# A change to a kernel

A Trainium2 kernel in raw Bass. Each change is traced through the code before it is run; then its result is given, and at the end why.

## The inputs

From the reference program:

~~~python
kernel_name = 'mk_xattn_ffn_d1_seqx_r4_1e1269'
~~~

The reference program's inputs, by name, type and shape:

~~~text
x: float32 [4, 512, 512]
ctx_512: float32 [4, 512, 128]
L0_xattn_W0: float32 [8, 128, 64]
L0_xattn_a_self0: float32 [8, 64]
L0_xattn_a_neigh0: float32 [8, 64]
L0_xattn_b0: float32 [8, 64]
L0_xattn_W1: float32 [8, 512, 64]
L0_xattn_a_self1: float32 [8, 64]
L0_xattn_a_neigh1: float32 [8, 64]
L0_xattn_b1: float32 [8, 64]
L0_ffn_gate_up_proj: float32 [4, 512, 1024]
L0_ffn_down_proj: float32 [4, 512, 512]
~~~

## The kernel

This version passes the check below. Parts that the changes do not touch are left out, as marked.

~~~python
from contextlib import ExitStack
import concourse.bass as bass
from concourse import mybir
F32 = mybir.dt.float32
F32R = mybir.dt.float32r
BF16 = mybir.dt.bfloat16
I32 = mybir.dt.int32
U32 = mybir.dt.uint32
ALU = mybir.AluOpType
ACT = mybir.ActivationFunctionType
AX = mybir.AxisListType
RMAX = bass.bass_isa.ReduceOp.max
RSUM = bass.bass_isa.ReduceOp.add
P = 128
RING = 9
HEXP = 4
Q = 32
YB = 3
WARM = 28
HI, LO = 0, 1
TERMS = ((HI, HI), (HI, LO), (LO, HI))
LN_EPS = 1e-5
MASK = 1e10
ROUNDINGS = 2.0 ** -20
UNDERFLOW = 110.0
GENERAL_SIGNALS = (
# ... lines 27 to 34 left out
class General:
    def __init__(self, nc, gen, sems, bank, dram, sizes):
        self.nc, self.t, self.s, self.bank, self.dram = nc, gen, sems, bank, dram
        self.B, self.N, self.D, self.F_IN, self.H, self.FO, self.E, self.KC, self.DI = sizes
        self.loads = (4, self.KC + 3)
    def layer_no(self, b, layer):
        return b * 2 + layer
    def head_no(self, b, layer, h):
        return b * (2 * self.H) + h + layer * self.H
    def unit(self, b, layer, h, e):
        return b * (2 * self.H * self.E) + h * self.E + (layer * self.H * self.E + e)
    def chunk_no(self, b, layer, c):
        return b * (1 + self.KC) + layer + c
    def sync(self, sp):
        t, s, d, B, E, KC, H = self.t, self.s, self.dram, self.B, self.E, self.KC, self.H
# ... lines 50 to 88 left out
        t, s, B, E, nc = self.t, self.s, self.B, self.E, self.nc
# ... lines 90 to 104 left out
        t, s, B, E, KC, H, nc, bank = self.t, self.s, self.B, self.E, self.KC, self.H, self.nc, self.bank
# ... lines 106 to 154 left out
    def vector(self, dve):
        t, s, B, E, KC, H, FO = self.t, self.s, self.B, self.E, self.KC, self.H, self.FO
        nc, bank, unit = self.nc, self.bank, self.unit
# ... lines 158 to 161 left out
            def adj(e):
                return (t["x"][:, e, :].rearrange("p (g r) -> p g r", r=E),
                        t["mask"][:, e, :, :].rearrange("p r g -> p g r"), s["adj"])
# ... lines 165 to 226 left out
        with dve.Fori(0, E) as g:
            def free():
                dve.wait_ge(s["turned"], 1 + g * KC + B * (1 + KC))
# ... lines 230 to 240 left out
            for b in range(B):
                dve.wait_ge(s["down"], 1 + g * B + (b + 1))
                nc.vector.tensor_tensor(t["x"][:, b, :], t["x"][:, b, :], bank[3][:, :], ALU.add)\
                    .then_inc(s["out"], 1)
    def tensor(self, pe):
        t, s, B, E, KC, H, FO, DI = self.t, self.s, self.B, self.E, self.KC, self.H, self.FO, self.DI
        nc, bank = self.nc, self.bank
# ... lines 248 to 319 left out
def build(nc, x, ctx, W0, a_self0, a_neigh0, b0, W1, a_self1, a_neigh1, b1, gate_up, down, out,
          ctx_t, W0_t, W1_t, b0_t, b1_t, gate_up_t, down_t):
    B, N, D = x.shape
    F_IN = ctx.shape[2]
    H, _, FO = W0.shape
    E = gate_up.shape[0]
    KC = D // P
    DI = down.shape[1]
# ... lines 328 to 330 left out
    out_rows = out.rearrange("b (g e) d -> b e g d", e=E)
    ctx_rows = ctx.rearrange("b (g t) f -> b g t f", t=E)
    y_table = [nc.dram_tensor(f"y_table{b}", [N, D], F32).ap() for b in range(B)]
    f_table = [nc.dram_tensor(f"f_table{b}", [N, 1], U32).ap() for b in range(B)]
    y_rows = [table.rearrange("(g t) d -> t g d", t=E) for table in y_table]
    f_rows = [table.rearrange("(g e) o -> g (e o)", e=E) for table in f_table]
    with ExitStack() as stack:
        def sem(name):
            return stack.enter_context(nc.semaphore(name))
        def sb_in(where):
            return lambda name, shape, dt=F32: where.enter_context(nc.sbuf_tensor(name, shape, dt))
        main = ExitStack()
        sb = sb_in(main)
        x_sb = sb("x_sb", [P, B, E, D])
        acts = sb("acts", [P, 2, KC, 2, D], F32R)
        wide = sb("wide", [P, KC, 2, D], F32R)
        ring = sb("ring", [P, RING, 2, 2 * D], F32R)
# ... lines 348 to 388 left out
        inner_parts = wide
# ... lines 390 to 395 left out
        BEFORE_WIDE = B * E * D + 4 * KC * D
        BEFORE_CTX = BEFORE_WIDE + 2 * KC * D + 4 * RING * D
# ... lines 398 to 445 left out
            "down": gsb("gen_down", [P, KC, D]),
            "xn": gsb("gen_xn", [P, B, D]),
            "silu": gsb("gen_silu", [P, D]),
            "inner": gsb("gen_inner", [P, KC, B * P]),
        }
        bank = [stack.enter_context(nc.psum_tensor(f"bank{i}", [P, 512], F32)) for i in range(8)]
        Z_BANK = (0, 1, 2, 3, 4, 5, 6, 1, 4, 7, 6, 0, 4, 6, 3, 7)
        Y_BANK = (7, 0, 2, 3, 5, 1, 2, 3, 7, 5, 0, 1, 2, 6, 5, 0)
        XN_BANK = (4, 3, 3, 3, 2, 5, 3, 4)
        GATE_BANK = (4, 7, 5, 6, 2, 5, 2, 3, 3, 2, 7, 4, 6, 3, 3, 7)
        UP_BANK = (1, 2, 0, 0, 6, 0, 6, 0, 0, 6, 2, 0, 5, 6, 0, 1)
        IN_BANK = (6, 1, 1, 3)
        DOWN_BANK = (4, 7, 1, 7, 4, 7, 5, 1, 7, 1, 4, 2, 5, 4, 6, 3)
        SURE_BANK = 0
        x_loaded = [sem(f"x_loaded{b}") for b in range(B)]
        ctx_loaded = [sem(f"ctx_loaded{b}") for b in range(B)]
        w_loaded = [sem(f"w_loaded{f}") for f in range(3)]
        w0_first = sem("w0_first")
        b0_loaded = sem("b0_loaded")
        b0_made = sem("b0_made")
        b1_loaded = sem("b1_loaded")
        ring_loaded = [sem(f"ring_loaded{s}") for s in range(RING)]
        y_stored = [sem(f"y_stored{t}") for t in range(E)]
        f_stored = [sem(f"f_stored{b}") for b in range(B)]
        ff_loaded = [[sem(f"ff_loaded{b}_{v}") for v in range(2)] for b in range(B)]
        gathered = [[sem(f"gathered{b}_{v}") for v in range(2)] for b in range(B)]
        again_loaded = sem("again_loaded")
        out_stored = sem("out_stored")
# ... lines 474 to 503 left out
        xn_made = sem("xn_made")
# ... lines 505 to 508 left out
        xnT_lo = sem("xnT_lo")
        gate_done = sem("gate_done")
        up_done = sem("up_done")
        silu_made = sem("silu_made")
        in_made = sem("in_made")
        in_hi = sem("in_hi")
        first_in_lo = sem("first_in_lo")
        in_lo = sem("in_lo")
        in_lo_dve = sem("in_lo_dve")
        in_read = sem("in_read")
        in_turned = sem("in_turned")
        down_done = sem("down_done")
        out_made = sem("out_made")
        small_made = sem("small_made")
        all_made = sem("all_made")
        bound_step = sem("bound_step")
        sure_made = sem("sure_made")
        sure_counted = sem("sure_counted")
        flag_made = sem("flag_made")
        W1_v = W1.rearrange("h (c p) o -> p c h o", p=P)
        GU_v = gate_up.rearrange("e (k p) d -> e p k d", p=P)
        DN_v = down.rearrange("e (i p) d -> e p i d", p=P)
        FIRST_KINDS = (("G", 0), ("G", 1), ("G", 2), ("G", 3), ("D", 0), ("D", 1))
        KINDS = (("G", 0), ("G", 1), ("D", 0), ("G", 2), ("G", 3), ("D", 1))
        PER_E = len(KINDS)
        def kind_of(r):
            return (KINDS if r >= PER_E else FIRST_KINDS)[r % PER_E]
        def gu_ring(e, c):
            return PER_E * e + (KINDS if e else FIRST_KINDS).index(("G", c))
        def dn_ring(e, j):
            return PER_E * e + (KINDS if e else FIRST_KINDS).index(("D", j))
        R_LO_DVE = (1, 5, 6, 7, 8, 9, 10, 11, 12, 13, 14, 15, 16, 17, 18, 19, 20, 21, 22, 23)
        H_LO_DVE = (0, 1, 2, 3, 9, 10, 12, 13, 14, 15)
        IN_LO_DVE = (4, 5, 6, 7, 8, 9, 10, 11)
        BELOW_DVE = (0, 2)
        def wait_r_lo(engine, r):
            if r in R_LO_DVE:
                engine.wait_ge(r_lo_dve, R_LO_DVE.index(r) + 1)
            else:
                engine.wait_ge(r_lo, r + 1 - sum(g < r for g in R_LO_DVE))
        def wait_h_lo(engine, n):
            if n in H_LO_DVE:
                engine.wait_ge(h_lo, H_LO_DVE.index(n) + 1)
            else:
                engine.wait_ge(h_lo_pool, n + 1 - sum(g < n for g in H_LO_DVE))
        def wait_in_lo(engine, n):
            if n in IN_LO_DVE:
                engine.wait_ge(in_lo_dve, IN_LO_DVE.index(n) + 1)
            else:
                engine.wait_ge(in_lo, n - KC + 1 - sum(g < n for g in IN_LO_DVE))
        gen_sems = {name: sem("gen_" + name) for name in GENERAL_SIGNALS}
        general = General(nc, gen, gen_sems, bank, dict(
            x=x_rows, ctx=ctx_rows, W0=W0, a_self0=a_self0, a_neigh0=a_neigh0, b0=b0, W1=W1_v, a_self1=a_self1,
            a_neigh1=a_neigh1, b1=b1, gate_up=GU_v, down=DN_v, out=out), (B, N, D, F_IN, H, FO, E, KC, DI))
        def unless_sure(engine, program):
            engine.wait_ge(flag_made, 1)
            n_sure = engine.value_load(flag[0:1, 0:1])
            with engine.If(n_sure < B * N):
                engine.wait_ge(out_stored, 16 * B * E)
                program(engine)
        def unless_sure_hinted(engine, program, mark):
            engine.wait_ge(flag_made, 1)
            n_sure = engine.value_load(flag[0:1, 0:1])
            name = f"general_{nc.next_id()}"
            engine.br_lt(n_sure, B * N, on_true=name + "_run", on_false=name + "_end").branch_hint(mark)
            with nc.body(name + "_run", valid_engines=[engine.engine]):
                engine.wait_ge(out_stored, 16 * B * E)
                program(engine)
                engine.br(name + "_end")
            nc.switch_bb(name + "_end")
        block = stack.enter_context(nc.Block(no_gpsimd_drain=True))
        @block.sync
        def _(sp):
            def load_ctx(b):
                sp.dma_start(ctxT[:, b, :], ctx_t[b]).then_inc(ctx_loaded[b], 16)
            def load_b1(_):
                sp.dma_start(b1_rows[:, :], b1_t).then_inc(b1_loaded, 16)
            def load_w(f):
                sp.dma_start(wide_raw[:, 2 * f - 2:2 * f, LO, :], W1_t[f - 1]).then_inc(w_loaded[f], 16)
            def load_x(b):
                sp.dma_start(x_sb[:, b, :, :], x_rows[b]).then_inc(x_loaded[b], 16)
            def load_r(r):
                if r >= RING:
                    e, (kind, c) = (r - RING) // PER_E, kind_of(r - RING)
                    if kind == "G":
                        sp.wait_ge(up_done, KC * e + (c + 1 if e else KC))
                    elif c == 0 and e:
                        sp.wait_ge(in_read, (KC - 1) * (e - 1) + 2)
                    else:
                        sp.wait_ge(down_done, B * (e + 1))
                elif r == 6:
                    sp.wait_ge(h_done, KC * 3)
# ... lines 601 to 603 left out
                src = gate_up_t[r // PER_E, c] if kind == "G" else down_t[r // PER_E, c]
                sp.dma_start(ring_raw[:, r % RING, LO, :], src).then_inc(ring_loaded[r % RING], 16)
            def store_y(n):
                sp.wait_ge(y_made, n + 1)
                sp.dma_start(y_rows[n // E][n % E], val[:, n % E, :]).then_inc(y_stored[n % E], 16)
            def store_f(b):
                sp.wait_ge(f_made, E * (b + 1))
                sp.dma_start(f_rows[b], f_row[:, b, :]).then_inc(f_stored[b], 16)
            def move_xn(e):
                if e == 2:
                    sp.wait_ge(y_done, E * B)
                else:
                    sp.wait_ge(up_done, 2 * KC)
                sp.wait_ge(xn_blocked, B * (e - 1))
                for i in range(P // Q):
                    for q in range(P // Q):
                        src = blocks[Q * i:Q * (i + 1), :, :, :].rearrange("r (k q) b t -> r k q (b t)", q=P // Q)
                        sp.dma_start(acts_raw[Q * q:Q * (q + 1), (e - 1) % 2, :, LO, i * P:(i + 1) * P],
                                     src[:, :, q, :]).then_inc(xn_moved[e - 2], 16)
            def store_out(e, b):
                sp.wait_ge(out_made, B * e + b + 1)
                sp.dma_start(out_rows[b, e], x_sb[:, b, e, :]).then_inc(out_stored, 16)
            def again_ctx():
                for t in range(E):
                    sp.wait_ge(y_stored[t], 16 * B)
                sp.dma_start(val[:, :, :].rearrange("p b (t f) -> p b t f", t=E),
                             ctx_rows.rearrange("b g t f -> g b t f")).then_inc(again_loaded, 16)
            def again_w():
                sp.wait_ge(small_made, 1)
                sp.wait_ge(y_made, B * E)
                sp.dma_start(val[:, 0:2, :], W1_t[0]).then_inc(again_loaded, 16)
                sp.dma_start(val[:, 2:4, :], W1_t[1]).then_inc(again_loaded, 16)
                sp.dma_start(yexp[:, 0, :], W0_t).then_inc(again_loaded, 16)
                for j, a in enumerate((a_self0, a_neigh0, a_self1, a_neigh1)):
                    sp.dma_start(a_abs[:, j, :], a).then_inc(again_loaded, 16)
            def again_x(b):
                if b == 0:
                    sp.wait_ge(small_made, 6)
                else:
                    sp.wait_ge(xstat_made, E * b)
                sp.dma_start(val[:, :, :], x_rows[b]).then_inc(again_loaded, 16)
# ... lines 645 to 710 left out
            again_x(2)
            again_x(3)
            store_out(1, 2)
            store_out(1, 3)
            store_out(2, 0)
            load_r(23)
            store_out(2, 1)
            store_out(2, 2)
            store_out(2, 3)
            store_out(3, 0)
            store_out(3, 1)
            store_out(3, 2)
            store_out(3, 3)
            unless_sure(sp, general.sync)
            sp.wait_ge(out_stored, 16 * B * E)
        @block.gpsimd
        def _(pool):
            nc.gpsimd.memset(ones[:, :], 1.0).then_inc(consts_made, 1)
            nc.gpsimd.memset(ident[:, :], 0.0).then_inc(consts_made, 1)
            nc.gpsimd.memset(minus_one[:, :], -1.0).then_inc(consts_made, 1)
            nc.gpsimd.memset(rowmax[:, :], 0.0).then_inc(consts_made, 1)
            nc.gpsimd.memset(minus_half[:, :], -0.5).then_inc(consts_made, 1)
            pool.wait_ge(consts_made, 5)
            nc.gpsimd.affine_select(out=ident[:, :], in_=ident[:, :], compare_op=ALU.not_equal, fill=1.0, base=0,
                                    pattern=[[-1, P]], channel_multiplier=1).then_inc(consts_made, 1)
            def l0_parts(n, loaded, raw, parts):
                pool.wait_ge(loaded, 16)
                nc.gpsimd.tensor_copy(parts[:, HI, :], raw).then_inc(l0_hi, 1)
                pool.wait_ge(l0_hi, n + 1)
                nc.gpsimd.tensor_tensor(parts[:, LO, :], raw, parts[:, HI, :].bitcast(F32), ALU.subtract)\
                    .then_inc(l0_lo, 1)
            def w0_parts():
                pool.wait_ge(w0_first, 16)
                l0_parts(0, w_loaded[0], W0_f[:, :], W0p)
            def ctx_parts(n, b):
                l0_parts(n, ctx_loaded[b], ctxT[:, b, :], ctxp[b])
            def r_low(r):
                pool.wait_ge(r_hi, r + 1)
                nc.gpsimd.tensor_tensor(ring[:, r % RING, LO, :], ring_raw[:, r % RING, LO, :],
                                        ring[:, r % RING, HI, :].bitcast(F32), ALU.subtract).then_inc(r_lo, 1)
            def h_low(b, c):
                n = KC * b + c
                pool.wait_ge(h_hi, n + 1)
                nc.gpsimd.tensor_tensor(hT[:, b % 2, c, LO, :], hexp[:, n % HEXP, :],
                                        hT[:, b % 2, c, HI, :].bitcast(F32), ALU.subtract).then_inc(h_lo_pool, 1)
            def follow(b, e):
                pool.wait_ge(f_stored[b], 16)
                if e >= 2:
                    pool.wait_ge(ff_loaded[b][e % 2], 16)
                nc.gpsimd.indirect_dma_start(
                    out=ff_row[:, b, e:e + 1], out_offset=None, in_=f_table[b][:, :],
                    in_offset=bass.IndirectOffsetOnAxis(ap=f_row[:, b, e:e + 1], axis=0))\
                    .then_inc(ff_loaded[b][e % 2], 16)
            def gather(b, e):
                for t in range(E):
                    pool.wait_ge(y_stored[t], 16 * (b + 1))
                pool.wait_ge(ff_loaded[b][e % 2], 16 * (e // 2 + 1))
                pool.wait_ge(row_found, E * b + e + 1)
                if e >= 2:
                    pool.wait_ge(x2stat_made, B * (e - 2) + b + 1)
                nc.gpsimd.indirect_dma_start(
                    out=x_sb[:, b, e, :], out_offset=None, in_=y_table[b][:, :],
                    in_offset=bass.IndirectOffsetOnAxis(ap=ff_row[:, b, e:e + 1], axis=0),
                    compute_op=ALU.add).then_inc(gathered[b][e % 2], 16)
            def x2_inverse(e, b):
                last = b + 1 if e == 0 else b + 2
                pool.wait_ge(x2mv_made, 2 * (B * e + last))
                nc.gpsimd.tensor_tensor(rstd[:, e, b:last], veps[:, e, b:last], minus_half[:, b:last], ALU.pow)\
                    .then_inc(rstd_made, 1)
            def inner_low(e, c):
                n = KC * e + c
                pool.wait_ge(in_hi, n + 1)
                nc.gpsimd.tensor_tensor(inner_parts[:, c, LO, :], sil[:, c, :],
                                        inner_parts[:, c, HI, :].bitcast(F32), ALU.subtract).then_inc(in_lo, 1)
            def x_inverse():
                pool.wait_ge(xmv_made, B * E + 1)
                nc.gpsimd.tensor_tensor(xrstd[:, :], xveps[:, :], minus_half[:, :], ALU.pow).then_inc(xmv_made, 1)
            def all_maxima():
                pool.wait_ge(small_made, 6)
                nc.gpsimd.partition_all_reduce(allmax[:, :], rowmax[:, :], P, RMAX).then_inc(all_made, 1)
                nc.gpsimd.partition_all_reduce(allsum[:, :], rowsum[:, :], P, RSUM).then_inc(all_made, 1)
# ... lines 792 to 808 left out
            follow(1, 1)
            pool.wait_ge(xn_made, 1)
            r_low(3)
            gather(1, 0)
# ... lines 813 to 855 left out
        def _(act):
            def w_high(f):
                act.wait_ge(w_loaded[f], 16)
                nc.scalar.mul(W1p[:, 2 * f - 2:2 * f, HI, :], wide_raw[:, 2 * f - 2:2 * f, LO, :], -1.0)\
                    .then_inc(w_hi, 1)
            def r_high(r):
                act.wait_ge(ring_loaded[r % RING], 16 * (r // RING + 1))
                nc.scalar.copy(ring[:, r % RING, HI, :], ring_raw[:, r % RING, LO, :]).then_inc(r_hi, 1)
            def h_exp_of(b, c):
                n = KC * b + c
                act.wait_ge(h_done, n + 1)
                if n >= HEXP:
                    wait_h_lo(act, n - HEXP)
                nc.scalar.activation(hexp[:, n % HEXP, :], bank[Z_BANK[n]][:, :], ACT.Exp, bias=b0_col[:, c:c + 1])\
                    .then_inc(h_exp, 1)
            def h_below(b, c):
                n = KC * b + c
                act.wait_ge(h_exp, n + 1)
                nc.scalar.activation(hexp[:, n % HEXP, :], hexp[:, n % HEXP, :], ACT.Relu, bias=ones[:, 0:1],
                                     scale=-1.0).then_inc(h_rest, 1)
            def h_high(b, c):
                n = KC * b + c
                act.wait_ge(h_made, n + 1)
                if b >= 2:
                    act.wait_ge(y_done, E * (b - 1))
                if n in BELOW_DVE:
                    nc.scalar.mul(hT[:, b % 2, c, HI, :], hexp[:, n % HEXP, :], -1.0).then_inc(h_hi, 1)
                else:
                    nc.scalar.copy(hT[:, b % 2, c, HI, :], hexp[:, n % HEXP, :]).then_inc(h_hi, 1)
            def seed(n):
                if n == 0:
                    act.wait_ge(warm_done, WARM)
                    act.wait_ge(b1_loaded, 16)
                nc.scalar.activation(bank[Y_BANK[n]][:, :], b1_rows[:, :], ACT.Identity, bias=ones[:, 0:1])\
                    .then_inc(y_seeded, 1)
            def y_exp_of(n):
                act.wait_ge(y_done, n + 1)
                if n >= YB:
                    act.wait_ge(y_made, n - YB + 1)
                nc.scalar.activation(yexp[:, n % YB, :], bank[Y_BANK[n]][:, :], ACT.Exp, bias=minus_one[:, 0:1])\
                    .then_inc(y_exp, 1)
            def turned_xn(e, b):
                n = B * e + b
                act.wait_ge(xn_turned, n + 1)
                turned = bank[XN_BANK[n]][:, :].rearrange("p (k g) -> p k g", k=KC)
                if e == 0:
                    if b >= 2:
                        act.wait_ge(up_done, b - 1)
                    nc.scalar.copy(first_xnT[:, b % 2, :, HI, :], turned).then_inc(xnT_hi, 1)
                else:
                    act.wait_ge(y_done, E * (B - 1))
                    nc.scalar.copy(xnT[:, (e - 1) % 2, :, HI, b * P:(b + 1) * P], turned).then_inc(xnT_hi, 1)
            def moved_xn(e, k):
                act.wait_ge(xn_moved[e - 2], 16 * 16)
                nc.scalar.copy(xnT[:, (e - 1) % 2, k, HI, :], acts_raw[:, (e - 1) % 2, k, LO, :]).then_inc(xnT_hi, 1)
            def first_silu(b):
                act.wait_ge(gate_done, b + 1)
                if b == 1:
                    act.wait_ge(h_done, KC * B)
                if b >= 2:
                    act.wait_ge(in_turned, b - 1)
                nc.scalar.activation(first_sil[:, 1 - b % 2, :], bank[GATE_BANK[b]][:, :], ACT.Silu)\
                    .then_inc(silu_made, 1)
            def first_inner_high(b):
                act.wait_ge(in_turned, b + 1)
                if b == 0:
                    act.wait_ge(h_done, KC * B)
                if b >= 2:
                    act.wait_ge(down_done, b - 1)
                nc.scalar.copy(first_parts[:, b % 2, :, HI, :],
                               bank[IN_BANK[b]][:, :].rearrange("p (c g) -> p c g", c=KC)).then_inc(in_hi, 1)
# ... lines 927 to 939 left out
            def inner_high(e, c):
                n = KC * e + c
                act.wait_ge(in_made, n + 1)
                if e == 1:
                    act.wait_ge(y_done, E * B)
                elif c < KC - 1:
                    act.wait_ge(in_read, (KC - 1) * (e - 2) + c + 1)
                else:
                    act.wait_ge(down_done, B * e)
                nc.scalar.copy(inner_parts[:, c, HI, :], sil[:, c, :]).then_inc(in_hi, 1)
            act.dma_start(W0_f[:, 0:P], W0_t[:, 0:P]).then_inc(w0_first, 16)
            act.dma_start(b0_col[:, :], b0_t).then_inc(b0_loaded, 16)
            act.dma_start(W0_f[:, P:D], W0_t[:, P:D]).then_inc(w_loaded[0], 16)
            act.wait_ge(consts_made, 3)
            nc.scalar.activation(colsum[:, :], ones[:, :], ACT.Exp)
            act.wait_ge(b0_loaded, 16)
            nc.scalar.mul(b0_neg[:, :], b0_col[:, :], -1.0).then_inc(b0_made, 1)
            h_exp_of(0, 0)
            w_high(1)
            h_exp_of(0, 1)
            h_exp_of(0, 2)
            h_high(0, 0)
            seed(0)
            h_below(0, 1)
            h_exp_of(0, 3)
            act.wait_ge(h_made, 1)
            seed(1)
            h_high(0, 1)
            h_below(0, 3)
            act.wait_ge(h_made, 3)
            seed(2)
            w_high(2)
            act.wait_ge(h_made, 4)
            seed(3)
            h_exp_of(1, 0)
            h_high(0, 2)
# ... lines 976 to 1125 left out
        def _(dve):
            def w_low(f):
                dve.wait_ge(w_hi, f)
                cols = slice(2 * f - 2, 2 * f)
                nc.vector.scalar_tensor_tensor(W1p[:, cols, LO, :], wide_raw[:, cols, LO, :], -1.0,
                                               W1p[:, cols, HI, :].bitcast(F32), ALU.mult, ALU.subtract)\
                    .then_inc(w_lo, 1)
            def r_low(r):
                dve.wait_ge(r_hi, r + 1)
                nc.vector.tensor_tensor(ring[:, r % RING, LO, :], ring_raw[:, r % RING, LO, :],
                                        ring[:, r % RING, HI, :].bitcast(F32), ALU.subtract).then_inc(r_lo_dve, 1)
            def h_below(b, c):
                n = KC * b + c
                dve.wait_ge(h_exp, n + 1)
                nc.vector.tensor_scalar(hexp[:, n % HEXP, :], hexp[:, n % HEXP, :], 1.0, -1.0, ALU.min, ALU.add)\
                    .then_inc(h_neg, 1)
            def h_value(b, c):
                n = KC * b + c
                if n in BELOW_DVE:
                    dve.wait_ge(h_neg, BELOW_DVE.index(n) + 1)
                    nc.vector.scalar_tensor_tensor(hexp[:, n % HEXP, :], bank[Z_BANK[n]][:, :], b0_col[:, c:c + 1],
                                                   hexp[:, n % HEXP, :], ALU.add, ALU.max).then_inc(h_made, 1)
                else:
                    before = n - sum(g < n for g in BELOW_DVE)
# ... lines 1150 to 1155 left out
            def h_low(b, c):
                n = KC * b + c
                dve.wait_ge(h_hi, n + 1)
                if n in BELOW_DVE:
                    nc.vector.scalar_tensor_tensor(hT[:, b % 2, c, LO, :], hexp[:, n % HEXP, :], -1.0,
                                                   hT[:, b % 2, c, HI, :].bitcast(F32), ALU.mult, ALU.subtract)\
                        .then_inc(h_lo, 1)
                else:
                    nc.vector.tensor_tensor(hT[:, b % 2, c, LO, :], hexp[:, n % HEXP, :],
                                            hT[:, b % 2, c, HI, :].bitcast(F32), ALU.subtract).then_inc(h_lo, 1)
            def y_value(n):
                dve.wait_ge(y_exp, n + 1)
                if n >= E:
                    dve.wait_ge(y_stored[n % E], 16 * (n // E))
                nc.vector.scalar_tensor_tensor(val[:, n % E, :], yexp[:, n % YB, :], 1.0, bank[Y_BANK[n]][:, :],
                                               ALU.min, ALU.max).then_inc(y_made, 1)
            def find_top(b, e):
                if e == 0:
                    dve.wait_ge(x_loaded[b], 16)
                nc.vector.max(top8[:, b, e, :], x_sb[:, b, e, :]).then_inc(top_found, 1)
            def find_row(b, e):
                dve.wait_ge(top_found, E * b + e + 1)
                nc.vector.max_index(found[:, b, e, :], top8[:, b, e, :], x_sb[:, b, e, :]).then_inc(row_found, 1)
            def rows(b):
                dve.wait_ge(row_found, E * (b + 1))
                for e in range(E):
                    nc.vector.tensor_scalar(f_row[:, b, e:e + 1], found[:, b, e, 0:1], float(N - 1), None,
                                            ALU.min).then_inc(f_made, 1)
            def x2_stats(e, b):
                dve.wait_ge(gathered[b][e % 2], 16 * (e // 2 + 1))
                nc.vector.bn_stats(x2stat[:, e, b, :], x_sb[:, b, e, :]).then_inc(x2stat_made, 1)
            def x2_moments(e, b):
                dve.wait_ge(x2stat_made, B * e + b + 1)
                nc.vector.bn_aggr(x2mv[:, e, b, :], x2stat[:, e, b, :]).then_inc(x2mv_made, 1)
                dve.wait_ge(x2mv_made, 2 * (B * e + b) + 1)
                nc.vector.tensor_scalar(veps[:, e, b:b + 1], x2mv[:, e, b, 1:2], LN_EPS, None, ALU.add)\
                    .then_inc(x2mv_made, 1)
            def normalize(e, b):
                dve.wait_ge(rstd_made, b + 1 if e == 0 else B + 2 * (e - 1) + b // 2 + 1)
                if e == 3:
                    dve.wait_ge(xn_blocked, b + 1)
                elif e > 0:
                    dve.wait_ge(xn_turned, B * (e - 1) + b + 1)
                nc.vector.tensor_scalar(xn[:, b, :], x_sb[:, b, e, :], x2mv[:, e, b, 0:1], rstd[:, e, b:b + 1],
                                        ALU.subtract, ALU.mult).then_inc(xn_made, 1)
            def turned_low(e, b):
                n = B * e + b
                dve.wait_ge(xnT_hi, n + 1)
                turned = bank[XN_BANK[n]][:, :].rearrange("p (k g) -> p k g", k=KC)
                parts = first_xnT[:, b % 2, :, :, :] if e == 0 else xnT[:, (e - 1) % 2, :, :, b * P:(b + 1) * P]
                nc.vector.tensor_tensor(parts[:, :, LO, :], turned, parts[:, :, HI, :].bitcast(F32), ALU.subtract)\
                    .then_inc(xnT_lo, 1)
            def block_xn(e, b):
                dve.wait_ge(xn_made, B * e + b + 1)
                if e == 2:
                    dve.wait_ge(up_done, B)
                else:
                    dve.wait_ge(xn_moved[0], 16 * 16)
                nc.vector.transpose(blocks[:, :, b, :], xn[:, b, :].rearrange("p (j t) -> p j t", t=Q))\
                    .then_inc(xn_blocked, 1)
            def moved_low(e, k):
                dve.wait_ge(xnT_hi, B * e + k + 1)
                nc.vector.tensor_tensor(xnT[:, (e - 1) % 2, k, LO, :], acts_raw[:, (e - 1) % 2, k, LO, :],
                                        xnT[:, (e - 1) % 2, k, HI, :].bitcast(F32), ALU.subtract).then_inc(xnT_lo, 1)
            def first_inner(b):
                dve.wait_ge(silu_made, b + 1)
                dve.wait_ge(up_done, b + 1)
                nc.vector.tensor_tensor(first_sil[:, 1 - b % 2, :], bank[UP_BANK[b]][:, :], first_sil[:, 1 - b % 2, :],
                                        ALU.mult).then_inc(in_made, 1)
            def first_inner_low(b):
                dve.wait_ge(in_hi, b + 1)
                nc.vector.tensor_tensor(first_parts[:, b % 2, :, LO, :],
                                        bank[IN_BANK[b]][:, :].rearrange("p (c g) -> p c g", c=KC),
                                        first_parts[:, b % 2, :, HI, :].bitcast(F32), ALU.subtract)\
                    .then_inc(first_in_lo, 1)
            def inner(e, c):
                n = KC * e + c
                dve.wait_ge(silu_made, n + 1)
                dve.wait_ge(up_done, n + 1)
                dst = sil[:, c, :]
                wide_up = bank[UP_BANK[n]][:, :]
                if e >= 2:
                    dst = dst.rearrange("p (b i t) -> p b i t", b=B, t=Q)
                    wide_up = wide_up.rearrange("p (i b t) -> p b i t", b=B, t=Q)
                nc.vector.tensor_tensor(dst, wide_up, dst, ALU.mult)\
                    .then_inc(in_made, 1)
            def inner_low(e, c):
                n = KC * e + c
                dve.wait_ge(in_hi, n + 1)
                nc.vector.tensor_tensor(inner_parts[:, c, LO, :], sil[:, c, :],
                                        inner_parts[:, c, HI, :].bitcast(F32), ALU.subtract).then_inc(in_lo_dve, 1)
            def output(e, b):
                n = B * e + b
                dve.wait_ge(down_done, n + 1)
                dve.wait_ge(xn_made, n + 1)
                nc.vector.scalar_tensor_tensor(x_sb[:, b, e, :], x_sb[:, b, e, :], 1.0, bank[DOWN_BANK[n]][:, :],
                                               ALU.subtract, ALU.add).then_inc(out_made, 1)
            def ctx_maximum():
                dve.wait_ge(again_loaded, 16)
                dve.wait_ge(consts_made, 6)
                nc.vector.tensor_reduce(rowmax[:, 0:1], val[:, :, :], AX.XY, ALU.max, apply_absolute_value=True)\
                    .then_inc(small_made, 1)
            def small_maxima():
                dve.wait_ge(again_loaded, 16 * 8)
                nc.vector.tensor_reduce(rowsum[:, 0:1], yexp[:, 0, :], AX.X, ALU.max, apply_absolute_value=True)\
                    .then_inc(small_made, 1)
                nc.vector.tensor_reduce(rowsum[:, 1:1 + KC], val[:, :, :], AX.X, ALU.max, apply_absolute_value=True)\
                    .then_inc(small_made, 1)
                for layer in range(2):
                    nc.vector.tensor_reduce(rowmax[0:H, 1 + layer:2 + layer], a_abs[:, 2 * layer:2 * layer + 2, :],
                                            AX.XY, ALU.add, apply_absolute_value=True).then_inc(small_made, 1)
                nc.vector.tensor_reduce(rowmax[:, 3:4], b0_col[:, :], AX.X, ALU.max,
                                        apply_absolute_value=True).then_inc(small_made, 1)
            def x_stats(b, e):
                dve.wait_ge(again_loaded, 16 * (9 + b))
                if b == 0 and e == 0:
                    dve.wait_ge(x2mv_made, 2 * B * E)
                nc.vector.bn_stats(xstat[:, b, e, :], val[:, e, :]).then_inc(xstat_made, 1)
            def x_moments():
                dve.wait_ge(xstat_made, B * E)
                for t in range(B * E):
                    nc.vector.bn_aggr(xmv[:, t, :], xstat[:, t // E, t % E, :]).then_inc(xmv_made, 1)
                dve.wait_ge(xmv_made, B * E)
                nc.vector.tensor_scalar(xveps[:, :], xmv[:, :, 1], LN_EPS, None, ALU.add).then_inc(xmv_made, 1)
            def check_rows():
                steps = [0]
                def step(ins):
                    steps[0] += 1
                    ins.then_inc(bound_step, 1)
                    dve.wait_ge(bound_step, steps[0])
                dve.wait_ge(all_made, 2)
                step(nc.vector.tensor_tensor(bound[:, 0:1], allmax[:, 0:1], allsum[:, 0:1], ALU.mult))
                step(nc.vector.tensor_reduce(colsum[:, :], allsum[:, 1:1 + KC], AX.X, ALU.add))
                step(nc.vector.tensor_tensor(bound[:, 1:2], bound[:, 0:1], allmax[:, 1:2], ALU.mult))
                step(nc.vector.scalar_tensor_tensor(bound[:, 2:3], bound[:, 0:1], 1.0, allmax[:, 3:4],
                                                    ALU.add, ALU.add))
                step(nc.vector.tensor_tensor(bound[:, 3:4], bound[:, 2:3], colsum[:, :], ALU.mult))
                step(nc.vector.tensor_tensor(bound[:, 4:5], bound[:, 3:4], allmax[:, 2:3], ALU.mult))
                step(nc.vector.tensor_tensor(bound[:, 5:6], bound[:, 1:2], bound[:, 4:5], ALU.add))
                step(nc.vector.tensor_scalar(bound[:, 5:6], bound[:, 5:6], 2.1, UNDERFLOW, ALU.mult, ALU.add))
                tops = top8[:, :, :, :].rearrange("p b e t -> p (b e) t")
                step(nc.vector.tensor_tensor(gap[:, :], tops[:, :, 0], tops[:, :, 1], ALU.subtract))
                step(nc.vector.tensor_tensor(lead[:, :], tops[:, :, 0], xmv[:, :, 0], ALU.subtract))
                dve.wait_ge(xmv_made, B * E + 2)
                step(nc.vector.scalar_tensor_tensor(gap[:, :], gap[:, :], MASK, xrstd[:, :], ALU.mult, ALU.mult))
                step(nc.vector.tensor_tensor(lead[:, :], lead[:, :], xrstd[:, :], ALU.mult))
                step(nc.vector.tensor_scalar(lead[:, :], lead[:, :], 1.0, MASK * ROUNDINGS, ALU.add, ALU.mult))
                step(nc.vector.scalar_tensor_tensor(sure[:, :], lead[:, :], bound[:, 5:6], gap[:, :], ALU.add,
                                                    ALU.is_lt))
                nc.vector.tensor_reduce(sure_n[:, :], sure[:, :], AX.X, ALU.add).then_inc(sure_made, 1)
            def count_flag():
                dve.wait_ge(sure_counted, 1)
                nc.vector.tensor_copy(flag[:, :], bank[SURE_BANK][0:1, 0:1]).then_inc(flag_made, 1)
# ... lines 1309 to 1532 left out
            output(2, 2)
            x_stats(3, 0)
            x_stats(3, 1)
            x_stats(3, 2)
            x_stats(3, 3)
            x_moments()
            inner(3, 1)
            r_low(23)
            inner(3, 2)
            inner(3, 3)
            output(2, 3)
            check_rows()
            output(3, 0)
            output(3, 1)
            output(3, 2)
            output(3, 3)
            count_flag()
            unless_sure_hinted(dve, general.vector, mark)
        @block.tensor
        def _(pe):
            def layer0(b, c):
                n = KC * b + c
                if b >= 2:
                    if c == 0:
                        pe.wait_ge(l0_lo, 3)
                    for j, (w, v) in enumerate(TERMS):
                        last = nc.tensor.matmul(bank[Z_BANK[n]][:, :], W0p[:, w, c * P:(c + 1) * P], ctxp[b][:, v, :],
                                                start=(j == 0), stop=(j == 2))
# ... lines 1561 to 1570 left out
            def layer1_part(n, c):
                b, t = n // E, n % E
                if c == 0:
                    pe.wait_ge(y_seeded, n + 1)
                for j, (w, v) in enumerate(TERMS):
                    last = nc.tensor.matmul(bank[Y_BANK[n]][:, :], hT[:, b % 2, c, w, t * P:(t + 1) * P],
                                            W1p[:, c, v, :], start=False, stop=(c == KC - 1 and j == 2),
                                            skip_group_check=True)
                if c == KC - 1:
                    last.then_inc(y_done, 1)
            def layer1(n):
                for c in range(KC):
                    layer1_part(n, c)
            def turn_xn(e, b):
                n = B * e + b
                pe.wait_ge(xn_made, n + 1)
                for k in range(KC):
                    last = nc.tensor.transpose(bank[XN_BANK[n]][:, k * P:(k + 1) * P], xn[:, b, k * P:(k + 1) * P],
                                               ident[:, :])
                last.then_inc(xn_turned, 1)
            def first_half(b, half, done):
                pe.wait_ge(xnT_lo, b + 1)
                if b == 0:
                    for c in range(KC):
                        wait_r_lo(pe, c)
                for k in range(KC):
                    for j, (w, v) in enumerate(TERMS):
                        last = nc.tensor.matmul(bank[(UP_BANK if half else GATE_BANK)[b]][:, :],
                                                first_xnT[:, b % 2, k, w, :],
                                                ring[:, 0:KC, v, (half * KC + k) * P:(half * KC + k + 1) * P],
                                                start=(k == 0 and j == 0), stop=(k == KC - 1 and j == 2))
                last.then_inc(done, 1)
            def first_gate(b):
                first_half(b, 0, gate_done)
            def first_up(b):
                first_half(b, 1, up_done)
            def turn_inner(b):
                pe.wait_ge(in_made, b + 1)
                for c in range(KC):
                    last = nc.tensor.transpose(bank[IN_BANK[b]][:, c * P:(c + 1) * P],
                                               first_sil[:, 1 - b % 2, c * P:(c + 1) * P], ident[:, :])
                last.then_inc(in_turned, 1)
            def first_down(b):
                pe.wait_ge(first_in_lo, b + 1)
                for i in range(KC):
                    r = dn_ring(0, i // 2)
                    if b == 0 and i % 2 == 0:
                        wait_r_lo(pe, r)
                    for j, (w, v) in enumerate(TERMS):
                        last = nc.tensor.matmul(bank[DOWN_BANK[b]][:, :], first_parts[:, b % 2, i, w, :],
                                                ring[:, r % RING, v, (i % 2) * D:(i % 2 + 1) * D],
                                                start=(i == 0 and j == 0), stop=(i == KC - 1 and j == 2))
                last.then_inc(down_done, 1)
            def expert_half(e, c, half, done):
                r = gu_ring(e, c)
                if c == 0:
                    pe.wait_ge(xnT_lo, B * (e + 1))
                wait_r_lo(pe, r)
                for k in range(KC):
                    col = (half * KC + k) * P
                    for j, (w, v) in enumerate(TERMS):
                        last = nc.tensor.matmul(bank[(UP_BANK if half else GATE_BANK)[KC * e + c]][:, :],
                                                ring[:, r % RING, w, col:col + P], xnT[:, (e - 1) % 2, k, v, :],
                                                start=(k == 0 and j == 0), stop=(k == KC - 1 and j == 2))
                last.then_inc(done, 1)
            def gate(e, c):
                expert_half(e, c, 0, gate_done)
            def up(e, c):
                expert_half(e, c, 1, up_done)
            def project_down(e, i, b):
                r = dn_ring(e, i // 2)
                for j, (w, v) in enumerate(TERMS):
                    last = nc.tensor.matmul(bank[DOWN_BANK[B * e + b]][:, :], inner_parts[:, i, w, b * P:(b + 1) * P],
                                            ring[:, r % RING, v, (i % 2) * D:(i % 2 + 1) * D],
                                            start=(i == 0 and j == 0), stop=(i == KC - 1 and j == 2))
                return last
            def down_of(e, i):
                wait_r_lo(pe, dn_ring(e, i // 2))
                wait_in_lo(pe, KC * e + i)
                for b in range(B):
                    last = project_down(e, i, b)
                last.then_inc(in_read, 1)
            def last_down(e, b):
                wait_r_lo(pe, dn_ring(e, 1))
                wait_in_lo(pe, KC * e + KC - 1)
                project_down(e, KC - 1, b).then_inc(down_done, 1)
            def count_sure():
                pe.wait_ge(sure_made, 1)
                nc.tensor.matmul(bank[SURE_BANK][0:1, 0:1], sure_n[:, 0:1], ones[:, 0:1], start=True, stop=True)\
                    .then_inc(sure_counted, 1)
            mark = pe.mark_branch_hint_location()
            pe.wait_ge(warm_made, 1)
            for k in range(WARM):
                nc.tensor.matmul(bank[7 - k // 4][:, k % 4 * P:(k % 4 + 1) * P], ones_bf[:, :], ones_bf[:, :], start=(k % 4 == 0), stop=True,
                                 skip_group_check=True)\
                    .then_inc(warm_done, 1)
            pe.wait_ge(consts_made, 6)
            layer0(0, 0)
            layer0(0, 1)
# ... lines 1670 to 1804 left out
            turn_xn(1, 2)
            pe.wait_ge(out_made, 1)
            turn_xn(1, 3)
            first_up(3)
# ... lines 1809 to 1816 left out
            up(1, 1)
            pe.wait_ge(out_made, 2)
            first_down(3)
            pe.wait_ge(silu_made, 5)
# ... lines 1821 to 1825 left out
            up(1, 3)
            pe.wait_ge(out_made, 4)
            pe.wait_ge(silu_made, 6)
            down_of(1, 0)
# ... lines 1830 to 1840 left out
            up(2, 1)
            pe.wait_ge(out_made, 6)
            gate(2, 2)
            pe.wait_ge(silu_made, 10)
# ... lines 1845 to 1849 left out
            up(2, 3)
            pe.wait_ge(out_made, 7)
            up(3, 0)
            pe.wait_ge(silu_made, 11)
            pe.wait_ge(out_made, 8)
            pe.wait_ge(silu_made, 12)
            pe.wait_ge(in_made, 11)
# ... lines 1857 to 1868 left out
            up(3, 2)
            pe.wait_ge(out_made, 9)
            gate(3, 3)
            pe.wait_ge(out_made, 10)
            up(3, 3)
            pe.wait_ge(in_made, 13)
            pe.wait_ge(out_made, 11)
            pe.wait_ge(in_made, 14)
            pe.wait_ge(silu_made, 15)
            down_of(3, 0)
            down_of(3, 1)
            down_of(3, 2)
            last_down(3, 0)
            last_down(3, 1)
            last_down(3, 2)
            pe.wait_ge(in_made, 15)
            count_sure()
            last_down(3, 3)
            unless_sure_hinted(pe, general.tensor, mark)
_INS = ['x', 'ctx_512', 'L0_xattn_W0', 'L0_xattn_a_self0', 'L0_xattn_a_neigh0', 'L0_xattn_b0', 'L0_xattn_W1',
        'L0_xattn_a_self1', 'L0_xattn_a_neigh1', 'L0_xattn_b1', 'L0_ffn_gate_up_proj', 'L0_ffn_down_proj']
def _layouts(np, inputs):
    ctx, W0, W1 = (np.asarray(inputs[n]) for n in ('ctx_512', 'L0_xattn_W0', 'L0_xattn_W1'))
    gate_up, down = (np.asarray(inputs[n]) for n in ('L0_ffn_gate_up_proj', 'L0_ffn_down_proj'))
    b0, b1 = (np.asarray(inputs[n]) for n in ('L0_xattn_b0', 'L0_xattn_b1'))
    B, N, F = ctx.shape
    E, D, _ = gate_up.shape
    C = D // P
    return dict(
        ctx_t=np.ascontiguousarray(ctx.reshape(B, P, N // P, F).transpose(0, 3, 2, 1).reshape(B, F, N)),
# ... lines 1899 to 1905 left out
def kernel(**inputs):
# ... lines 1907 to 1912 left out
    for name in _INS:
        a = _np.ascontiguousarray(inputs[name])
        arrays[f"in_{name}"] = a
        args.append(nc.dram_tensor(f"in_{name}", a.shape, _mybir.dt.from_np(a.dtype), kind="ExternalInput").ap())
    shape = inputs['x'].shape
    args.append(nc.dram_tensor("out_0", shape, _mybir.dt.float32, kind="ExternalOutput").ap())
    host = _layouts(_np, inputs)
    for name, a in host.items():
        arrays[f"in_{name}"] = a
        args.append(nc.dram_tensor(f"in_{name}", a.shape, _mybir.dt.from_np(a.dtype), kind="ExternalInput").ap())
# ... lines 1923 to 1926 left out
~~~

## The check

Each version is built for the chip and then run in the instruction-level simulator with its race detector on. The run must end, and the outputs must be finite and agree with the reference within bounds. A version can fail by a data race, a semaphore race, a deadlock, NaN or inf, wrong values, a read of memory that it has not written, or a refusal by the build. The simulator fills memory that was never written with NaN and refuses most reads of bytes that still belong to an earlier tile.

## Change 1, to the kernel above

~~~diff
--- before.py
+++ after.py
@@ -455,6 +455,8 @@
         GATE_BANK = (4, 7, 5, 6, 2, 5, 2, 3, 3, 2, 7, 4, 6, 3, 3, 7)
         UP_BANK = (1, 2, 0, 0, 6, 0, 6, 0, 0, 6, 2, 0, 5, 6, 0, 1)
         IN_BANK = (6, 1, 1, 3)
+        HALVES = ((0, D // 2), (D // 2, D))
+        HALF_BANK = (2, 7)
         DOWN_BANK = (4, 7, 1, 7, 4, 7, 5, 1, 7, 1, 4, 2, 5, 4, 6, 3)
         SURE_BANK = 0
         x_loaded = [sem(f"x_loaded{b}") for b in range(B)]
@@ -518,6 +520,7 @@
         in_read = sem("in_read")
         in_turned = sem("in_turned")
         down_done = sem("down_done")
+        three_added = sem("three_added")
         out_made = sem("out_made")
         small_made = sem("small_made")
         all_made = sem("all_made")
@@ -564,7 +567,7 @@
             engine.wait_ge(flag_made, 1)
             n_sure = engine.value_load(flag[0:1, 0:1])
             with engine.If(n_sure < B * N):
-                engine.wait_ge(out_stored, 16 * B * E)
+                engine.wait_ge(out_stored, 16 * (B * E + 1))
                 program(engine)
         def unless_sure_hinted(engine, program, mark):
             engine.wait_ge(flag_made, 1)
@@ -572,7 +575,7 @@
             name = f"general_{nc.next_id()}"
             engine.br_lt(n_sure, B * N, on_true=name + "_run", on_false=name + "_end").branch_hint(mark)
             with nc.body(name + "_run", valid_engines=[engine.engine]):
-                engine.wait_ge(out_stored, 16 * B * E)
+                engine.wait_ge(out_stored, 16 * (B * E + 1))
                 program(engine)
                 engine.br(name + "_end")
             nc.switch_bb(name + "_end")
@@ -623,6 +626,10 @@
             def store_out(e, b):
                 sp.wait_ge(out_made, B * e + b + 1)
                 sp.dma_start(out_rows[b, e], x_sb[:, b, e, :]).then_inc(out_stored, 16)
+            def store_half(h):
+                lo, hi = HALVES[h]
+                sp.wait_ge(out_made, B * E + h)
+                sp.dma_start(out_rows[B - 1, E - 1][:, lo:hi], x_sb[:, B - 1, E - 1, lo:hi]).then_inc(out_stored, 16)
             def again_ctx():
                 for t in range(E):
                     sp.wait_ge(y_stored[t], 16 * B)
@@ -720,9 +727,10 @@
             store_out(3, 0)
             store_out(3, 1)
             store_out(3, 2)
-            store_out(3, 3)
+            store_half(0)
+            store_half(1)
             unless_sure(sp, general.sync)
-            sp.wait_ge(out_stored, 16 * B * E)
+            sp.wait_ge(out_stored, 16 * (B * E + 1))
         @block.gpsimd
         def _(pool):
             nc.gpsimd.memset(ones[:, :], 1.0).then_inc(consts_made, 1)
@@ -959,8 +967,8 @@
             h_exp_of(0, 1)
             h_exp_of(0, 2)
             h_high(0, 0)
+            h_below(0, 1)
             seed(0)
-            h_below(0, 1)
             h_exp_of(0, 3)
             act.wait_ge(h_made, 1)
             seed(1)
@@ -1250,6 +1258,19 @@
                 dve.wait_ge(xn_made, n + 1)
                 nc.vector.scalar_tensor_tensor(x_sb[:, b, e, :], x_sb[:, b, e, :], 1.0, bank[DOWN_BANK[n]][:, :],
                                                ALU.subtract, ALU.add).then_inc(out_made, 1)
+            def add_three_chunks():
+                n = B * E - 1
+                dve.wait_ge(in_read, (KC - 1) * (E - 1))
+                dve.wait_ge(xn_made, n + 1)
+                nc.vector.scalar_tensor_tensor(x_sb[:, B - 1, E - 1, :], x_sb[:, B - 1, E - 1, :], 1.0,
+                                               bank[DOWN_BANK[n]][:, :], ALU.subtract, ALU.add).then_inc(three_added, 1)
+            def output_half(h):
+                lo, hi = HALVES[h]
+                if h == 0:
+                    dve.wait_ge(three_added, 1)
+                dve.wait_ge(down_done, B * E + h)
+                nc.vector.tensor_tensor(x_sb[:, B - 1, E - 1, lo:hi], x_sb[:, B - 1, E - 1, lo:hi],
+                                        bank[HALF_BANK[h]][:, lo:hi], ALU.add).then_inc(out_made, 1)
             def ctx_maximum():
                 dve.wait_ge(again_loaded, 16)
                 dve.wait_ge(consts_made, 6)
@@ -1542,10 +1563,12 @@
             inner(3, 3)
             output(2, 3)
             check_rows()
+            add_three_chunks()
             output(3, 0)
             output(3, 1)
             output(3, 2)
-            output(3, 3)
+            output_half(0)
+            output_half(1)
             count_flag()
             unless_sure_hinted(dve, general.vector, mark)
         @block.tensor
@@ -1642,7 +1665,8 @@
                 for j, (w, v) in enumerate(TERMS):
                     last = nc.tensor.matmul(bank[DOWN_BANK[B * e + b]][:, :], inner_parts[:, i, w, b * P:(b + 1) * P],
                                             ring[:, r % RING, v, (i % 2) * D:(i % 2 + 1) * D],
-                                            start=(i == 0 and j == 0), stop=(i == KC - 1 and j == 2))
+                                            start=(i == 0 and j == 0),
+                                            stop=(i == KC - (2 if B * e + b == B * E - 1 else 1) and j == 2))
                 return last
             def down_of(e, i):
                 wait_r_lo(pe, dn_ring(e, i // 2))
@@ -1654,6 +1678,18 @@
                 wait_r_lo(pe, dn_ring(e, 1))
                 wait_in_lo(pe, KC * e + KC - 1)
                 project_down(e, KC - 1, b).then_inc(down_done, 1)
+            def last_half(h):
+                r, (lo, hi) = dn_ring(E - 1, 1), HALVES[h]
+                if h == 0:
+                    pe.wait_ge(out_made, B * (E - 1))
+                    wait_r_lo(pe, r)
+                    wait_in_lo(pe, KC * E - 1)
+                for j, (w, v) in enumerate(TERMS):
+                    last = nc.tensor.matmul(bank[HALF_BANK[h]][:, lo:hi],
+                                            inner_parts[:, KC - 1, w, (B - 1) * P:B * P],
+                                            ring[:, r % RING, v, (KC - 1) % 2 * D + lo:(KC - 1) % 2 * D + hi],
+                                            start=(j == 0), stop=(j == 2))
+                last.then_inc(down_done, 1)
             def count_sure():
                 pe.wait_ge(sure_made, 1)
                 nc.tensor.matmul(bank[SURE_BANK][0:1, 0:1], sure_n[:, 0:1], ones[:, 0:1], start=True, stop=True)\
@@ -1883,7 +1919,8 @@
             last_down(3, 2)
             pe.wait_ge(in_made, 15)
             count_sure()
-            last_down(3, 3)
+            last_half(0)
+            last_half(1)
             unless_sure_hinted(pe, general.tensor, mark)
 _INS = ['x', 'ctx_512', 'L0_xattn_W0', 'L0_xattn_a_self0', 'L0_xattn_a_neigh0', 'L0_xattn_b0', 'L0_xattn_W1',
         'L0_xattn_a_self1', 'L0_xattn_a_neigh1', 'L0_xattn_b1', 'L0_ffn_gate_up_proj', 'L0_ffn_down_proj']
~~~

### Trace

1. The hunks in order, with B=E=KC=4 and D=512.
- Names: `HALVES` = ((0,256),(256,512)), `HALF_BANK` = (2,7), and one semaphore `three_added`.
- `unless_sure`, `unless_sure_hinted` and the closing sync wait: `out_stored` target goes from 256 to 272.
- Sync: `store_half(0)` and `store_half(1)` replace `store_out(3, 3)`.
- Scalar: `h_below(0, 1)` moves ahead of `seed(0)` (hexp slot 1, bank 7).
- Vector: `add_three_chunks` (x_sb[:,3,3,:], bank 3) goes before `output(3, 0)`; two `output_half` calls (banks 2 and 7) replace `output(3, 3)`.
- Tensor: `project_down` stop flag for unit 15; `last_half(0)` and `last_half(1)` replace `last_down(3, 3)`.

2. Store counts. The stores on `out_stored` are 15 whole tiles plus 2 halves, 17 in all, so 17*16 = 272. `16 * (B * E + 1)` is 272. The only printed waits on it ask for the full total, so no intermediate value is misread. A target above 255 is nothing new: `xn_moved` is already awaited at 256.

3. `out_made`. Outputs 0 to 14 give 15, `output_half(0)` gives 16 and `output_half(1)` gives 17. `store_half(h)` waits for 16+h. `add_three_chunks` increments `three_added` and not `out_made`, so its earlier position does not shift `output(3, 0)`, which still makes 13. The tensor waits on out_made (up to 11 in the printed tail, then 12) keep their meaning.

4. `down_done`. `first_down` gives 4, `last_down` for e=1 and e=2 gives 8, and e=3 with b=0..2 gives 3, total 15. `last_half(0)` makes 16 and `last_half(1)` makes 17. `output_half` waits for `B * E + h`, that is 16 then 17. All increments come from matmuls of one engine, which the Trainium skill's TensorE page says complete in program order.

5. `in_read`. `down_of` increments once for each i in 0..2 and e in 1..3, which is 9. `add_three_chunks` waits for (KC-1)*(E-1) = 9. The ninth increment sits on the last matmul of b=3, i=2, so bank DOWN_BANK[15]=3 holds chunks 0, 1 and 2 of unit 15. Does a group stay open there? `stop=(i == KC - (2 if B * e + b == B * E - 1 else 1) and j == 2)` gives i==2 for unit 15 and i==3 for the rest. `last_down(3, 3)` is gone, so no later matmul in the ordinary path accumulates into bank 3.

6. Sum. `add_three_chunks` stores x - 1 + chunks 0..2; each half then adds chunk 3 for its columns. `last_half` uses stationary `inner_parts[:, 3, w, 384:512]`, the same slice as project_down with i=3, b=3. Its moving columns are `(KC - 1) % 2 * D + lo`, which parses as 1*512+lo: 512:768, then 768:1024. The ring is 2*D = 1024 wide, so both are in bounds. dn_ring(3,1) = 18+5 = 23, slot 5. start is at j=0 and stop at j=2, three terms. The result is the old sum in another association, a rounding-level change.

7. Bank 2 reuse. Its late users are GATE[9], UP[10] and DOWN[11]. DOWN[11] is read by `output(2, 3)`, the twelfth out_made. Is the tensor wait of 11 too weak? `last_half(0)` adds `pe.wait_ge(out_made, B * (E - 1))`, which is 12. No user of bank 2 with index 12 or above exists in GATE, UP or DOWN. The earlier readers precede DOWN[11]'s writer.

8. Bank 7 reuse. Its late users are DOWN[8] and GATE[15]. GATE[15] is read by the silu of unit 15 on scalar, and `last_half(1)` has no silu wait of its own. `last_half(0)` does `wait_in_lo(pe, KC * E - 1)`, n=15, not in IN_LO_DVE, so in_lo >= 15-4+1-8 = 4, the fourth increment (12, 13, 14, 15). That instruction waits `in_hi` 16, which waits `in_made` 16, which waits `silu_made` 16. The chain covers the scalar read of bank 7. The body of silu_of is left out; its increment is what `inner` already relies on.

9. Bank collisions at the tail. Vector reads bank 3 (three chunks), 5, 4, 6, then 2, then 7, then 0 for the flag. While vector reads 3, tensor may write 5, 4, 6, 0, 2 or 7. While vector reads 2, tensor writes at most 7. `output_half(1)` waits for down_done 17. No two of these meet in one bank.

10. Bank 3 before the third expert's down. GATE[14]=3 is read by silu 14; tensor waits `silu_made` 15 before `down_of(3, 0)`. DOWN[15] then owns the bank, so the early vector read has no other writer near it.

11. x_sb[:,3,3,:] is written earlier than before. Its readers are x2_stats, normalize and the store. `dve.wait_ge(xn_made, n + 1)` asks for 16, the last normalize, and x2 stats precede it through the rstd chain. The DRAIN after a Vector op does not make a same-engine read-after-write safe, by the Trainium skill's VectorE page; `output_half(0)` waits `three_added` 1, and half 1 follows that wait on the same queue. `store_half(0)` reads columns 0:256 while half 1 writes 256:512, so they are disjoint.

12. Deadlock question: vector now waits for in_read 9 before `output(3, 0)`. Reaching 9 needs out_made 11, in_made 14, silu_made 15, ring low parts 22 and 23 and inner low parts 12 to 14. Vector issues `r_low(23)`, `inner(3, 3)` and `output(2, 3)` earlier. The scalar copies for e=3, c<3 wait in_read of at most 6, and c=3 waits down_done 12. None needs output(3,*). normalize(3,3) must precede the e=3 matmuls, hence xn_made 16 is also upstream. `count_sure` waits sure_made, from check_rows, which is ahead of the new call. No cycle follows. The gpsimd order is left out and untouched.

13. Scalar swap. `h_below(0, 1)` waits `h_exp` 2; scalar has issued three h_exp_of by then, so the wait is met by its own work. It touches hexp slot 1 and ones, guarded by `act.wait_ge(consts_made, 3)`. `h_rest` order stays (0,1) then (0,3). `seed(0)` keeps its warm_done and b1_loaded waits before writing bank 7, and seeds still run 0, 1, 2. Nothing in h_below needs those waits, since it touches only hexp slot 1 and ones.

14. Legality. `output_half` has one PSUM input, f32; the outputs of `last_half` are 256 columns inside a single bank. One semaphore is added; the full count cannot be formed from the printed lines.

15. Weighing: every new count agrees and no fault was found. The riskiest access is the `last_half(1)` write of bank 7 over gate 15, closed by `wait_in_lo(pe, KC * E - 1)`; next is bank 2, closed by the out_made 12 wait. The forecast is that the version passes.

Verdict before the run: it passes the check (chance of passing: 93 in 100).

### Result

The version passed the check.

## Why change 1 passed

A near version failed with a data race:

~~~text
PsumBankConflict: PSUM bank conflict (core 0): DVE READ(bank3) and the earlier PE WRITE(bank3) both use PSUM bank 3, partitions 0-31, and nothing orders them: the earlier instruction is PE instruction #880 and engine DVE is only synchronized with PE instructions through #877.
Prior Instruction I-3679 :  PE Matmult out=[dt.float32@bank3_set+256:[[512, 128], [1, 256]]] in=[dt.float32r@ring_set+11008:[[18432, 128], [1, 256]], dt.float32r@wide_set+3968:[[4096, 128], [1, 128]]] start_tensor_calc=False stop_tensor_calc=True tile_size=(128, 128) tile_position=(0, 0)  update:S[down_done]++1
[cut]
~~~

From that version to this one (the hunks that bear on the fault; 3 others are left out):

~~~diff
--- before.py
+++ after.py
@@ -457,4 +457,5 @@
         IN_BANK = (6, 1, 1, 3)
         HALVES = ((0, D // 2), (D // 2, D))
+        HALF_BANK = (2, 7)
         DOWN_BANK = (4, 7, 1, 7, 4, 7, 5, 1, 7, 1, 4, 2, 5, 4, 6, 3)
         SURE_BANK = 0
@@ -1257,9 +1259,17 @@
                 nc.vector.scalar_tensor_tensor(x_sb[:, b, e, :], x_sb[:, b, e, :], 1.0, bank[DOWN_BANK[n]][:, :],
                                                ALU.subtract, ALU.add).then_inc(out_made, 1)
+            def add_three_chunks():
+                n = B * E - 1
+                dve.wait_ge(in_read, (KC - 1) * (E - 1))
+                dve.wait_ge(xn_made, n + 1)
+                nc.vector.scalar_tensor_tensor(x_sb[:, B - 1, E - 1, :], x_sb[:, B - 1, E - 1, :], 1.0,
+                                               bank[DOWN_BANK[n]][:, :], ALU.subtract, ALU.add).then_inc(three_added, 1)
             def output_half(h):
-                n, (lo, hi) = B * E - 1, HALVES[h]
-                dve.wait_ge(down_done, n + 1 + h)
-                nc.vector.scalar_tensor_tensor(x_sb[:, B - 1, E - 1, lo:hi], x_sb[:, B - 1, E - 1, lo:hi], 1.0,
-                                               bank[DOWN_BANK[n]][:, lo:hi], ALU.subtract, ALU.add).then_inc(out_made, 1)
+                lo, hi = HALVES[h]
+                if h == 0:
+                    dve.wait_ge(three_added, 1)
+                dve.wait_ge(down_done, B * E + h)
+                nc.vector.tensor_tensor(x_sb[:, B - 1, E - 1, lo:hi], x_sb[:, B - 1, E - 1, lo:hi],
+                                        bank[HALF_BANK[h]][:, lo:hi], ALU.add).then_inc(out_made, 1)
             def ctx_maximum():
                 dve.wait_ge(again_loaded, 16)
@@ -1669,13 +1680,14 @@
                 project_down(e, KC - 1, b).then_inc(down_done, 1)
             def last_half(h):
-                r, n, (lo, hi) = dn_ring(E - 1, 1), B * E - 1, HALVES[h]
+                r, (lo, hi) = dn_ring(E - 1, 1), HALVES[h]
                 if h == 0:
+                    pe.wait_ge(out_made, B * (E - 1))
                     wait_r_lo(pe, r)
                     wait_in_lo(pe, KC * E - 1)
                 for j, (w, v) in enumerate(TERMS):
-                    last = nc.tensor.matmul(bank[DOWN_BANK[n]][:, lo:hi],
+                    last = nc.tensor.matmul(bank[HALF_BANK[h]][:, lo:hi],
                                             inner_parts[:, KC - 1, w, (B - 1) * P:B * P],
                                             ring[:, r % RING, v, (KC - 1) % 2 * D + lo:(KC - 1) % 2 * D + hi],
-                                            start=False, stop=(h == 1 and j == 2))
+                                            start=(j == 0), stop=(j == 2))
                 last.then_inc(down_done, 1)
             def count_sure():
~~~

The place most exposed is the overlap at the tail: tensor writes the second half while vector reads the first. In the near version `last_half` wrote both halves to `bank[DOWN_BANK[n]]`, which is bank 3. Its `output_half(0)` waited only for `down_done` 16, so vector could read columns 0:256 while the second half's matmuls wrote 256:512.

The message fits that pair. The write is `bank3_set+256`, the last of three terms, and it increments `down_done`. It is PE #880, and vector is synchronized only through #877, three matmuls earlier, which is the end of half 0. The reader is likely `output_half(0)`, since the message prints only "DVE READ(bank3)".

Disjoint columns do not help. The Trainium skill's PSUM page states that two engines must be kept apart by bank and quadrant, not by address; the message applies the same rule.

Here `bank[HALF_BANK[h]]` puts the halves in banks 2 and 7, so the read of bank 2 meets at most a write of bank 7. Bank 3 is read by `add_three_chunks` after `in_read` 9, its last writer. `pe.wait_ge(out_made, B * (E - 1))` frees bank 2, and `wait_in_lo(pe, KC * E - 1)` frees bank 7.

On a chip. No chip run of this version is shown, and a pass in the simulator leaves that open.

The trace in hindsight. Step 9 decided it: "While vector reads 2, tensor writes at most 7". Steps 5, 7 and 8 supply the ordering around banks 3, 2 and 7, and their counts hold on recount: `in_read` 9, `out_made` 12, `in_lo` 4.

Step 11 is false in "Its readers are x2_stats, normalize and the store": `find_top` and `find_row` also read that tile. They are harmless, because `gather` waits for `row_found` before changing it and `x2_stats` waits for `gathered`.

Steps 8, 12 and 13 rest partly on left-out lines: the silu body, and parts of the gpsimd, scalar and tensor order. The pass settles, for the simulator, the deadlock doubt of step 12 and the semaphore count of step 14.

To carry over. When a last PSUM result is split so that vector can read one part while tensor writes the next, check that the parts lie in different banks or quadrants, not merely in different columns. Then check that each borrowed bank's last reader is ordered before the new write.
